# A change to a kernel

A Trainium2 kernel in Tile for eight cores. Each change is traced through the code before it is run; then its result is given, and at the end why.

## The inputs

From the reference program:

~~~python
kernel_name = 'mk_hybrid_d1_jaxref_r8_8d0e67'
~~~

The reference program's inputs, by name, type and shape, before any split over the cores:

~~~text
L0_attn_a_x: bfloat16 [1, 2048, 256]
L0_attn_a_Wq: bfloat16 [256, 256]
L0_attn_a_Wk: bfloat16 [64, 256]
L0_attn_a_Wv: bfloat16 [64, 256]
L0_attn_a_Wo: bfloat16 [256, 256]
L0_attn_a_bo: bfloat16 [256]
L0_attn_a_q_norm_w: bfloat16 [16]
L0_attn_a_k_norm_w: bfloat16 [16]
L0_attn_b_Wa: bfloat16 [256, 256]
L0_attn_b_Wx: bfloat16 [256, 256]
L0_attn_b_ba: bfloat16 [256]
L0_attn_b_bx: bfloat16 [256]
L0_attn_b_Lam: bfloat16 [256]
L0_ffn_gate_weight: bfloat16 [64, 256]
L0_ffn_Wg: bfloat16 [64, 176, 256]
L0_ffn_Wu: bfloat16 [64, 176, 256]
L0_ffn_Wd: bfloat16 [64, 256, 176]
L0_ffn_Sg: bfloat16 [352, 256]
L0_ffn_Su: bfloat16 [352, 256]
L0_ffn_Sd: bfloat16 [256, 352]
~~~

## The kernel

This version passes the check below. Parts that the changes do not touch are left out, as marked.

~~~python
import numpy as np
from concourse import mybir, bass
from concourse.kernels.custom_comms.mesh import tile_mesh_alltoall_device, tile_mesh_allgather_device
F32 = mybir.dt.float32
F16 = mybir.dt.float16
BF = mybir.dt.bfloat16
I16 = mybir.dt.int16
U32 = mybir.dt.uint32
AF = mybir.ActivationFunctionType
ALU = mybir.AluOpType
AX = mybir.AxisListType
ALL = [list(range(8))]
BIG = 30000.0
CHUNKS = ((0, 1), (1, 1), (2, 2), (4, 2), (6, 2))
def input_shard_spec():
    gh = ("core_b", "hbm")
    abh = ("core_a", "core_b", "hbm")
    return {
        "L0_attn_a_Wq": (gh, None),
        "L0_attn_a_Wk": (gh, None),
        "L0_attn_a_Wv": (gh, None),
        "L0_ffn_Wg": (abh, None, None),
        "L0_ffn_Wu": (abh, None, None),
        "L0_ffn_Wd": (abh, None, None),
    }
def _bf(a):
    return np.ascontiguousarray(a).astype(mybir.dt.np(BF))
def _tables():
    T = 2048
# ... lines 30 to 34 left out
    for pid in range(8):
# ... lines 36 to 49 left out
        lt = np.tile((np.arange(8) < pid).astype(np.float32), (128, 1))
        rows.append(np.concatenate([cos[tk].reshape(128, -1), sin[tk].reshape(128, -1), cos[tq].reshape(128, -1), sin[tq].reshape(128, -1), lt, 1 - lt], axis=1))
        masks.append(mb.reshape(128, 256))
    return np.stack(rows).astype(np.float32), _bf(np.stack(masks))
def _consts():
    p = np.arange(128)
# ... lines 56 to 65 left out
    io = np.tile(np.repeat(np.concatenate([np.arange(16), np.arange(6)]), 8).astype(np.float32), (128, 1))
# ... lines 67 to 72 left out
    ebase = np.tile(eb, (128, 1))
    f = np.concatenate([np.repeat(tok.reshape(128, 16), 8, axis=1), io, dm, ebase, np.eye(128)], axis=1).astype(np.float32)
    return _bf(np.eye(128)), _bf(np.concatenate([tri, ones, sh1, sh2], axis=1)), f
def kernel(tc, ins, outs):
    nc = tc.nc
    V, A, G, PE = nc.vector, nc.scalar, nc.gpsimd, nc.tensor
# ... lines 79 to 89 left out
    ENG = mybir.EngineType
    st = contextlib.ExitStack()
    with st:
        cp = st.enter_context(tc.tile_pool(name="cp", bufs=1))
        wn = st.enter_context(tc.tile_pool(name="wn", bufs=1))
        wp = st.enter_context(tc.tile_pool(name="wp", bufs=2))
        dr = st.enter_context(tc.tile_pool(name="dr", bufs=1, space=bass.MemoryType.DRAM))
        s = pid // 4
        x3 = x[0].rearrange("(j r i two) c -> two r i j c", r=2, i=64, two=2)
        xsb = cp.tile([128, 16, 256], BF, name="xsb")
        xsv = xsb[:].rearrange("p (j r) c -> p r j c", r=2)
        wqkv = cp.tile([96, 256], BF, name="wqkv")
        idb = cp.tile([128, 128], BF, name="idb")
# ... lines 103 to 106 left out
        for r in range(2):
            nc.sync.dma_start(out=xsv[0:64, r], in_=x3[bass.ds(par[1 - r], 1), r].rearrange("o i j c -> (o i) j c"))
            nc.scalar.dma_start(out=xsv[64:128, r], in_=x3[bass.ds(par[r], 1), r].rearrange("o i j c -> (o i) j c"))
        nc.gpsimd.dma_start(out=idb[:], in_=t_eye[:, :])
        tb = cp.tile([128, 400], F32, name="tb")
        nc.gpsimd.dma_start(out=tb[:], in_=t_core[bass.ds(pid, 1)].rearrange("o p c -> (o p) c"))
        nw = cp.tile([128, 32], BF, name="nw")
        nc.gpsimd.dma_start(out=nw[:, 0:16], in_=ins["L0_attn_a_q_norm_w"].rearrange("(o c) -> o c", o=1).broadcast_to([128, 16]))
        nc.gpsimd.dma_start(out=nw[:, 16:32], in_=ins["L0_attn_a_k_norm_w"].rearrange("(o c) -> o c", o=1).broadcast_to([128, 16]))
        cb = cp.tile([128, 512], BF, name="cb")
        nc.gpsimd.dma_start(out=cb[:], in_=t_cb[:, :])
        mbT = cp.tile([128, 2, 128], BF, name="mbT")
        nc.gpsimd.dma_start(out=mbT[:].rearrange("p r c -> p (r c)"), in_=t_mask[bass.ds(pid, 1)].rearrange("o p c -> (o p) c"))
        cs = cp.tile([128, 520], F32, name="cs")
        xres = cp.tile([128, 2, 256], BF, name="xres")
        o = 0
        def cut(n):
            nonlocal o
            r = cs[:, o : o + n]
            o += n
            return r
        tok_f, io_f, dmk, amk, ebase, idf = cut(128), cut(176), cut(8), cut(16), cut(64), cut(128)
        tri, ones, sh1, sh2 = (cb[:, 128 * i : 128 * i + 128] for i in range(4))
# ... lines 130 to 132 left out
        eps = cp.tile([128, 4], F32, name="eps")
        G.memset(eps[:, 0:1], 1e-5)
        G.memset(eps[:, 1:2], 0.25)
        nid = cp.tile([128, 128], BF, name="nid")
        G.tensor_scalar(out=nid[:], in0=idb[:], scalar1=-4096.0, scalar2=None, op0=ALU.mult)
        nat = st.enter_context(tc.tile_pool(name="nat", bufs=1))
        ogn = nat.tile([128, 3, 2, 256], BF, name="ogn")
        gwn = nat.tile([64, 256], BF, name="gwn")
        sgn = nat.tile([88, 2, 4, 256], BF, name="sgn")
        sdn = nat.tile([128, 2, 352], BF, name="sdn")
        gun = nat.tile([88, 2, 8, 2, 256], BF, name="gun")
        dn = nat.tile([128, 8, 2, 176], BF, name="dn")
        vecs = wn.tile([128, 8], BF, name="vecs")
        bo = wn.tile([128, 256], BF, name="bo")
        guT = wn.tile([128, 8, 2, 2, 2, 88], BF, name="guT")
        dT = wn.tile([88, 8, 2, 256], BF, name="dT")
        sgT = wn.tile([128, 2, 2, 4, 88], BF, name="sgT")
        sdT = wn.tile([88, 4, 256], BF, name="sdT")
        oT = wn.tile([128, 3, 2, 256], BF, name="oT")
        gwT = wn.tile([128, 2, 2, 64], BF, name="gwT")
        gws = nat.tile([64, 2, 256], BF, name="gws")
        gwm = nat.tile([64, 1], F32, name="gwm")
        tokt = cp.tile([128, 128], F16, name="tokt")
        tokh = tokt[:].rearrange("p (t e) -> p t e", e=8)
        iot = cp.tile([128, 176], I16, name="iot")
        dmh = cp.tile([128, 8], F16, name="dmh")
        io16, io6 = (t.rearrange("p (a e) -> p a e", e=8) for t in (iot[:, 0:128], iot[:, 128:176]))
        def weight_loads():
# ... lines 161 to 173 left out
            nc.sync.dma_start(out=cs[:], in_=t_cf[:, :])
            nc.sync.dma_start(out=xres[:], in_=x[0].rearrange("(d p s) c -> d p s c", d=8, p=128)[bass.ds(pid, 1)].rearrange("o p s c -> (o p) s c"))
        jobs = []
        for i in range(3):
# ... lines 178 to 187 left out
        vf = cp.tile([128, 6], F32, name="vf")
        ysb = cp.tile([128, 8, 64], F32, name="ysb")
        t0 = cp.tile([128, 2], F32, name="lt0")
        t1 = cp.tile([128, 2], F32, name="lt1")
        with tc.tile_pool(name="ap", bufs=1) as ap, tc.tile_pool(name="as", bufs=2) as asb:
            KT = ap.tile([128, 16, 128], BF, name="KT")
            QT = ap.tile([128, 2, 8, 128], BF, name="QT")
            vv = ap.tile([128, 16, 33], BF, name="vv")
            with tc.tile_pool(name="psP", bufs=8, space=bass.MemoryType.PSUM) as psP:
                def pps():
                    return psP.tile([128, 512], F32, name="p", tag="p")
                pvz = ap.tile([128, 396], BF, name="pvz")
                G.memset(pvz[:], 0.0)
                G.memset(vv[:, :, 16:17], 1.0)
                kaug = ap.tile([128, 16, 64], BF, name="kaug")
                qaug = ap.tile([128, 8, 2, 2, 64], BF, name="qaug")
                G.memset(kaug[:, :, 48:64], 0.0)
                G.memset(qaug[:, :, :, :, 48:64].rearrange("p j a b c -> p (j a b) c"), 0.0)
                def tables(n, cos_, sin_, wofs, nm):
                    w = nw[:, wofs : wofs + 16].rearrange("p (u f) -> p u f", u=2).unsqueeze(1).to_broadcast([128, n, 2, 8])
                    r = []
                    for k, tr in ((0, cos_), (1, sin_)):
                        t = ap.tile([128, n, 16], F32, name=f"{nm}tab{k}")
                        G.tensor_tensor(out=t[:].rearrange("p n (u f) -> p n u f", u=2), in0=tr.unsqueeze(2).to_broadcast([128, n, 2, 8]), in1=w, op=ALU.mult)
                        r.append(t)
                    return r
                rt_q = tables(8, cosq, sinq, 0, "q")
                rt_k = tables(16, cosk, sink, 16, "k")
                wm = ap.tile([96, 2], F32, name="wm")
# ... lines 217 to 220 left out
                wh = ap.tile([96, 2, 256], BF, name="wh")
                V.tensor_scalar(out=wh[:, 0], in0=wqkv[:], scalar1=wm[:, 1:2], scalar2=None, op0=ALU.add)
                V.scalar_tensor_tensor(out=wh[:, 1], in0=wqkv[:], scalar=wm[:, 1:2], in1=wh[:, 0], op0=ALU.add, op1=ALU.subtract)
                wT = ap.tile([128, 2, 2, 96], BF, name="wT")
# ... lines 225 to 230 left out
                xT = ap.tile([128, 2, 8, 2, 128], BF, name="xT")
                for r in range(2):
                    for q2_ in range(2):
# ... lines 234 to 238 left out
                        for ck in range(2):
                            A.copy(xT[:, ck, 4 * q2_ : 4 * q2_ + 4, r, :], ptb[:, ck * 512 : ck * 512 + 512].rearrange("p (b c) -> p b c", b=4))
                pkv = pps()
                kvv = pkv[:].rearrange("p (b c) -> p b c", c=32)
# ... lines 243 to 256 left out
                q2 = ap.tile([128, 32, 16], F32, name="q2")
                A.activation(out=q2[:].rearrange("p h c -> p (h c)"), in_=pq[:], func=AF.Square)
                kv = ap.tile([128, 16, 32], F32, name="kv")
                A.copy(kv[:].rearrange("p b c -> p (b c)"), pkv[:])
                k2 = ap.tile([128, 16, 16], F32, name="k2")
                G.tensor_tensor(out=k2[:], in0=kv[:, :, 0:16], in1=kv[:, :, 0:16], op=ALU.mult)
                bst = ap.tile([128, 16, 6], F32, name="bst")
# ... lines 264 to 266 left out
                dm_ = ap.tile([128, 16], F32, name="dm_")
                va = ap.tile([128, 16], F32, name="va")
# ... lines 269 to 272 left out
                std = ap.tile([128, 16], F32, name="std")
                A.activation(out=std[:], in_=va[:], func=AF.Sqrt, scale=1.0 / 256)
                stb = ap.tile([128, 16], BF, name="stb")
# ... lines 276 to 280 left out
                sq = ap.tile([128, 48], F32, name="sq")
                rt = ap.tile([128, 48], F32, name="rt")
                den = ap.tile([128, 48], F32, name="den")
# ... lines 284 to 294 left out
                rstd = ap.tile([128, 16], F32, name="rstd")
                V.reciprocal(rstd[:], std[:])
                def rope(E_, src, n, h, cw, sw, rinv, dst, second, lo, nm):
                    bc = lambda t: t[:].unsqueeze(2).to_broadcast([128, n, h, 16])
                    sv = src.rearrange("p n (h c) -> p n h c", h=h)
                    t1 = ap.tile([128, n, h, 16], F32, name=nm + "t1")
                    t2 = ap.tile([128, n, h, 16], F32, name=nm + "t2")
                    ro = ap.tile([128, n, h, 16], F32, name=nm + "ro")
# ... lines 303 to 310 left out
                    E_.tensor_copy(hi, ro[:])
                    A.copy(sec, ro[:])
                    E_.tensor_tensor(out=low, in0=ro[:], in1=hi, op=ALU.subtract)
                kdst = lambda c: kaug[:, :, 16 * c : 16 * c + 16].unsqueeze(2)
# ... lines 315 to 317 left out
                vn = ap.tile([128, 16, 16], F32, name="vn")
# ... lines 319 to 324 left out
                def kts(k8, pool_tile):
                    ptb = pool_tile[:].bitcast(BF)
                    for i in range(8):
                        for g in range(2):
                            PE.transpose(ptb[64 * g : 64 * g + 64, i * 128 : i * 128 + 128], kaug[:, 8 * k8 + i], idb[:])
                    return lambda eng: eng(KT[:, 8 * k8 : 8 * k8 + 8].rearrange("p b c -> p (b c)"), ptb)
                def qts(hp):
                    ptb = pps()[:].bitcast(BF)
                    for j in range(8):
                        PE.transpose(ptb[:, j * 128 : j * 128 + 128], qaug[:, j, hp].rearrange("p b c -> p (b c)"), idb[:])
                    V.tensor_copy(QT[:, hp].rearrange("p b c -> p (b c)"), ptb)
                qts(0)
                kts(0, pps())(A.copy)
                qts(1)
            QTf = QT[:].rearrange("p h j c -> p h (j c)")
            with tc.tile_pool(name="psA", bufs=2, space=bass.MemoryType.PSUM) as psA, tc.tile_pool(name="psV", bufs=1, space=bass.MemoryType.PSUM) as psV, \
                    tc.tile_pool(name="psM", bufs=1, space=bass.MemoryType.PSUM) as psM, tc.manual_schedule(engines={ENG.PE, ENG.Activation, ENG.DVE}):
                pv = [psV.tile([128, 396], F32, name=f"pv{i}") for i in range(3)]
# ... lines 343 to 353 left out
                NS = len(strips)
                sS, sT, sP = {}, {}, {}
                def do_qk(i):
                    b, hp, nh, c0, w = strips[i]
                    stl = psA.tile([128, 2, 512], F32, name="st", tag="st")
                    diag = c0 == 64 * b
                    ovs = [stl[:, g, 0 : nh * w].rearrange("p (h c) -> p h c", h=nh) for g in range(2)]
                    for g in range(2):
                        PE.matmul(ovs[g], lhsT=KT[64 * g : 64 * g + 64, b], rhs=QTf[64 * g : 64 * g + 64, hp : hp + nh, c0 : c0 + w], start=True, stop=not diag)
                    if diag:
                        for g in range(2):
                            PE.matmul(ovs[g][:, :, 0:64], lhsT=mbT[64 * g : 64 * g + 64, b % 2, :],
                                      rhs=idb[64 * g : 64 * g + 64, 64 * g : 64 * g + 64].unsqueeze(1).to_broadcast([64, nh, 64]), start=False, stop=True)
                    sS[i] = stl
                def do_tanh(i):
                    w = strips[i][2] * strips[i][4]
                    tt = asb.tile([128, 2, 512], F32, name="tt", tag="tt", bufs=3)
                    A.activation(out=tt[:, :, 0:w], in_=sS.pop(i)[:, :, 0:w], func=AF.Tanh, scale=1.0 / 200)
                    sT[i] = tt
                def do_exp(i):
                    w = strips[i][2] * strips[i][4]
                    pp = asb.tile([128, 1024], F32, name="pp", tag="pp", bufs=4)
                    A.activation(out=pp[:, 0 : 2 * w].rearrange("p (k c) -> p k c", k=2), in_=sT.pop(i)[:, :, 0:w], func=AF.Exp, scale=50.0)
                    pl = asb.tile([128, 1024], BF, name="pl", tag="pl", bufs=3)
                    hv = pp[:].bitcast(BF).rearrange("p (c two) -> p c two", two=2)[:, :, 1]
                    V.tensor_tensor(out=pl[:, 0 : 2 * w], in0=pp[:, 0 : 2 * w], in1=hv[:, 0 : 2 * w], op=ALU.subtract)
                    sP[i] = (hv, pl)
                def do_pv(i):
# ... lines 382 to 384 left out
                    for g in range(2):
                        for hh in range(nh):
                            c = c0
                            while c < c0 + w:
                                n = min(c - c % 128 + 128, c0 + w) - c
                                tiles.append((n, c % 128, c // 128, 2 * (hp + hh) + g, (g * nh + hh) * w + c - c0))
                                c += n
                    for n, r0, j, h, q in sorted(tiles, key=lambda t: t[:2]):
                        ov = pvv[j // 3][r0 : r0 + n, j % 3, h]
                        PE.matmul(ov, lhsT=hv[:, q : q + n], rhs=vv[:, b], start=False, stop=False, skip_group_check=True)
                        PE.matmul(ov[:, 0:17], lhsT=pl[:, q : q + n], rhs=vv[:, b, 0:17], start=False, stop=False, skip_group_check=True)
                def finalise(k):
                    j0, nj_ = 3 * k, (3, 3, 2)[k]
                    pj = pv[k][:, 0 : nj_ * 132].rearrange("p (a c) -> p a c", c=33)
                    rc = asb.tile([128, 12], F32, name="rc", tag="rc")
                    yl = asb.tile([128, 12, 16], F32, name="yl", tag="yl")
                    m = nj_ * 4
                    V.reciprocal(rc[:, 0:m], pj[:, :, 16])
                    V.tensor_copy(yl[:, 0:m], pj[:, :, 17:33])
                    V.tensor_tensor(out=yl[:, 0:m], in0=pj[:, :, 0:16], in1=yl[:, 0:m], op=ALU.add)
                    V.tensor_tensor(out=ysb[:, j0 : j0 + nj_].rearrange("p j (h c) -> p (j h) c", h=4), in0=yl[:, 0:m], in1=rc[:, 0:m].unsqueeze(2).to_broadcast([128, m, 16]), op=ALU.mult)
                def do_job(k):
                    items, npart, dst = jobs[k]
                    ptb = psM.tile([128, 512], F32, name="m", tag="m")[:].bitcast(BF)
                    c = 0
                    for a_ in items:
                        n = a_.shape[0]
                        PE.transpose(ptb[0:npart, c : c + n], a_, idb[0:n, 0:n])
                        c += n
                    return lambda: V.tensor_copy(dst, ptb[0:npart, 0:c])
                do_qk(0)
                do_tanh(0)
# ... lines 417 to 421 left out
                for i in range(NS):
# ... lines 423 to 448 left out
                    if i == 20:
                        kt1 = kts(1, psM.tile([128, 512], F32, name="m", tag="m"))
# ... lines 451 to 453 left out
                        nj += 1
                    if i >= 1:
                        do_pv(i - 1)
                do_pv(NS - 1)
                finalise(2)
                A.activation(out=t0[:], in_=t0[:], func=AF.Ln, bias=1.0)
                A.activation(out=eps[:, 2:3], in_=t0[:, 0:1], func=AF.Sqrt, scale=0.0)
                V.tensor_tensor(out=t0[:], in0=t0[:], in1=t1[:], op=ALU.add)
                V.tensor_scalar(out=t0[:], in0=t0[:], scalar1=-4.0, scalar2=None, op0=ALU.mult)
                V.tensor_scalar(out=vf[:, 0:4], in0=vf[:, 0:4], scalar1=0.5, scalar2=None, op0=ALU.mult)
                assert nj == len(jobs) and evac is None
        psX = st.enter_context(tc.tile_pool(name="psX", bufs=8, space=bass.MemoryType.PSUM))
        st.enter_context(tc.manual_schedule(engines={ENG.PE, ENG.Activation, ENG.DVE}))
        def xps():
            return psX.tile([128, 512], F32, name="x", tag="x")
        yin = cp.tile([128, 2, 256], F32, name="yin")
        tile_mesh_alltoall_device(tc, yin[:].rearrange("p s (g f) -> p (s g) f", g=4), ysb[:], replica_groups=ALL)
        FL = "p a b -> p (a b)"
        one1 = ones[0:1, 0:128]
        px = [xps() for _ in range(2)]
        po = [xps() for _ in range(2)]
        for oc in range(2):
            ocs = slice(oc * 128, oc * 128 + 128)
            PE.matmul(px[oc][:, 0:256].rearrange("p (s c) -> p s c", s=2), lhsT=bo[0:1, ocs], rhs=one1.unsqueeze(1).to_broadcast([1, 2, 128]), start=True, stop=False)
            for s_ in range(2):
                PE.matmul(px[oc][:, s_ * 128 : s_ * 128 + 128], lhsT=xres[:, s_, ocs], rhs=idb[:], start=False, stop=False)
        for s_ in range(2):
            PE.matmul(po[s_][:, 0:256], lhsT=one1, rhs=bo[0:1, :], start=True, stop=False)
            PE.matmul(po[s_][:, 0:256], lhsT=idb[:], rhs=xres[:, s_], start=False, stop=False)
        y2 = (wp.tile([128, 2, 2, 128], BF, name="yh"), wp.tile([128, 2, 2, 128], BF, name="yl_"))
        for ck in range(2):
            pt = xps()
            for s_ in range(2):
                PE.transpose(pt[:, s_ * 128 : s_ * 128 + 128], yin[:, s_, ck * 128 : ck * 128 + 128], idf)
            pv2 = pt[:, 0:256].rearrange("p (s c) -> p s c", s=2)
            A.copy(y2[0][:, ck], pv2)
            V.tensor_tensor(out=y2[1][:, ck], in0=pv2, in1=y2[0][:, ck], op=ALU.subtract)
        x1T = (cp.tile([128, 2, 2, 128], BF, name="x1Th"), cp.tile([128, 2, 2, 128], BF, name="x1Tl"))
        x1 = cp.tile([128, 2, 256], F32, name="x1")
        for ck, h, oc in ((0, 0, 0), (0, 0, 1), (0, 1, 0), (0, 1, 1), (1, 0, 0), (1, 1, 0), (1, 0, 1), (1, 1, 1)):
            PE.matmul(px[oc][:, 0:256], lhsT=oT[:, 0, ck, oc * 128 : oc * 128 + 128], rhs=y2[h][:, ck].rearrange("p s c -> p (s c)"), start=False, stop=(ck + h == 2))
        def po_mm(s_):
            for ck in range(2):
                for h in range(2):
                    PE.matmul(po[s_][:, 0:256], lhsT=y2[h][:, ck, s_], rhs=oT[:, 0, ck], start=False, stop=(ck + h == 2))
        po_mm(0)
        for oc in range(2):
            pv2 = px[oc][:, 0:256].rearrange("p (s c) -> p s c", s=2)
            A.copy(x1T[0][:, oc], pv2)
            V.tensor_tensor(out=x1T[1][:, oc], in0=pv2, in1=x1T[0][:, oc], op=ALU.subtract)
        class Norm:
            def __init__(self, xi, pool, nm, out, rout):
                self.xi, self.out, self.r = xi, out, rout
                self.bs = pool.tile([128, 6], F32, name=nm + "bs")
                self.m2 = pool.tile([128, 2], F32, name=nm + "mv")
            def stats(self):
                V.bn_stats(out=self.bs[:], in_=self.xi)
                V.bn_aggr(out=self.m2[:], in_=self.bs[:])
                A.activation(out=self.r, in_=self.m2[:, 1:2], func=AF.Sqrt, bias=eps[:, 0:1])
            def apply(self):
                V.reciprocal(self.r, self.r)
                V.tensor_scalar(out=self.out, in0=self.xi, scalar1=self.m2[:, 0:1], scalar2=self.r, op0=ALU.subtract, op1=ALU.mult)
        def moe(xi, gT, natural, precise, L, mp, sink, mid):
            rdt = F32 if precise else BF
            W = 2 if precise else 1
            pg = xps()
            for s_ in range(2):
                n = 0
# ... lines 522 to 525 left out
            xl = mp.tile([128, 2, 256], F32, name=L + "xl")
            rs = mp.tile([128, 2], F32, name=L + "rs")
            nrm = [Norm(xi[:, s_], mp, f"{L}n{s_}", xl[:, s_], rs[:, s_ : s_ + 1]) for s_ in range(2)]
            natural()
            lgp = pg[:, 0:128].rearrange("p (s g e) -> p s g e", s=2, g=8)
            gm = mp.tile([128, 2, 8], F32, name=L + "gm")
            g8 = mp.tile([128, 2, 8], F32, name=L + "g8")
            gk = mp.tile([128, 2, 8], F32, name=L + "gk")
            ml = mp.tile([128, 2, 8, 8], F32, name=L + "ml")
            t8 = mp.tile([128, 2, 8], F32, name=L + "t8")
            mks = mp.tile([128, 8, 24], BF, name=L + "mks")
# ... lines 537 to 546 left out
            ms = mp.tile([128, 8, 8], BF, name=L + "ms")
            G.tensor_copy(ms[:], mks[:, :, 16:24])
            lg = mp.tile([128, 2, 64], F32, name=L + "lg")
            A.copy(lg[:].rearrange("p s e -> p (s e)"), pg[:, 0:128])
            for n_ in nrm:
                n_.stats()
            for n_ in nrm:
                n_.apply()
            xr = xl
            if not precise:
                xr = mp.tile([128, 2, 256], BF, name=L + "xr")
                A.copy(xr[:], xl[:])
            mE = mp.tile([128, 8, 24], BF, name=L + "mE")
            mA = mp.tile([128, 8, 64], BF, name=L + "mA")
            xd = dr.tile([2048, 256], rdt, name=L + "xd")
            with tc.collective(replica_groups=ALL, shared_outs=[mE[:], mA[:], xd[:]], sems=3) as cc:
                r0, r1, r2 = cc.sems
                i0 = cc.remote_dma_broadcast_einops(mE[:], mks[:], remote_sem=r0, rearrange="R p S f -> S p R f")
                i1 = cc.remote_dma_broadcast_einops(mA[:], ms[:].rearrange("p d e -> p (d e)"), remote_sem=r1, repeat="R p f -> S p R f")
                i2 = cc.remote_dma_broadcast_einops(xd[:].rearrange("(R p s) c -> p R (s c)", p=128, s=2), xr[:].rearrange("p s c -> p (s c)"), remote_sem=r2, repeat="R p f -> S p R f")
                cc.wait_inc(r0, i0, acquire=[mE[:]])
                cc.wait_inc(r1, i1, acquire=[mA[:]])
                cc.wait_inc(r2, i2, acquire=[xd[:]])
            xs = [mp.tile([128, 2, 256], BF, name=f"{L}xs{h}") for h in range(W)]
            hs = mp.tile([88, 4, 256], F32, name=L + "hs")
            hsh = [mp.tile([88, 4, 256], BF, name=f"{L}hsh{h}") for h in range(W)]
            acc = mp.tile([128, 2, 256], F32, name=L + "acc")
            sps = {}
            def sh_rows():
                pt = xps()
                pvx = pt[:] if precise else pt[:].bitcast(BF)[:, 0:512]
                for ck in range(2):
                    for s_ in range(2):
                        c = (ck * 2 + s_) * 128
                        PE.transpose(pvx[:, c : c + 128], xr[:, s_, ck * 128 : ck * 128 + 128], idf if precise else idb[:])
                A.copy(xs[0][:].rearrange(FL), pvx)
                sps["x"] = pvx
            def sh_rows_lo():
                pvx = sps.pop("x")
                if precise:
                    V.tensor_tensor(out=xs[1][:].rearrange(FL), in0=pvx, in1=xs[0][:].rearrange(FL), op=ALU.subtract)
            def sh_up(k):
                sps[k] = xps()
                for i in range(2):
                    n = 0
                    for ck in range(2):
                        for t in xs:
                            PE.matmul(sps[k][0:88, i * 256 : i * 256 + 256], lhsT=sgT[:, ck, i, k], rhs=t[:, ck], start=(n == 0), stop=(n == 2 * W - 1))
                            n += 1
                A.activation(out=hs[:, k], in_=sps[k][0:88, 0:256], func=AF.Silu)
            def sh_mul(k):
                p = sps.pop(k)
                if precise:
                    V.tensor_tensor(out=hs[:, k], in0=p[0:88, 256:512], in1=hs[:, k], op=ALU.mult)
                    A.copy(hsh[0][:, k], hs[:, k])
                else:
                    V.tensor_tensor(out=hsh[0][:, k], in0=p[0:88, 256:512], in1=hs[:, k], op=ALU.mult)
            def sh_lo(k):
                if precise:
                    V.tensor_tensor(out=hsh[1][:, k], in0=hs[:, k], in1=hsh[0][:, k], op=ALU.subtract)
            def sh_down(s_):
                pso = xps()
                n = 0
                for k in range(4):
                    for t in hsh:
                        PE.matmul(pso[:, 0:256], lhsT=t[:, k, s_ * 128 : s_ * 128 + 128], rhs=sdT[:, k], start=(n == 0), stop=(n == 4 * W - 1))
                        n += 1
                V.tensor_tensor(out=acc[:, s_], in0=pso[:, 0:256], in1=xi[:, s_], op=ALU.add)
            pp_ = xps()
            pos = pp_[:, 0:144].rearrange("p (s d e) -> p s d e", s=2, d=9)
            msE = mE[:, :, 16:24]
            PE.matmul(pos[:, :, 0:8], lhsT=tri, rhs=msE.unsqueeze(1).to_broadcast([128, 2, 8, 8]), start=True, stop=False, skip_group_check=True)
            for d in range(8):
                PE.matmul(pos[:, :, d + 1 : 9], lhsT=ones, rhs=msE[:, d].unsqueeze(1).unsqueeze(1).to_broadcast([128, 2, 8 - d, 8]), start=False, stop=False, skip_group_check=True)
            PE.matmul(pos[:, 1, 0:8], lhsT=idb[:], rhs=mE[:, :, 0:8], start=False, stop=False, skip_group_check=True)
            PE.matmul(pos[:, 0, 0:8], lhsT=nid[:], rhs=mE[:, :, 0:8], start=False, stop=False, skip_group_check=True)
            PE.matmul(pos[:, 1, 0:8], lhsT=nid[:], rhs=mE[:, :, 8:16], start=False, stop=True, skip_group_check=True)
            sh_rows()
            c1 = mp.tile([128, 8], F32, name=L + "c1")
            w_ = mp.tile([128, 2, 8, 8], F32, name=L + "w_")
            la = mp.tile([128, 2, 8, 8], F32, name=L + "la")
            z_ = mp.tile([128, 2, 8, 8], F32, name=L + "z_")
            V.tensor_scalar(out=c1[:], in0=pos[:, 0, 8], scalar1=-4097.0, scalar2=None, op0=ALU.add)
            V.tensor_scalar(out=w_[:], in0=pos[:, :, 0:8], scalar1=4096.0, scalar2=None, op0=ALU.add)
            V.tensor_tensor(out=la[:], in0=pos[:, :, 0:8], in1=c1[:].unsqueeze(1).unsqueeze(1).to_broadcast([128, 2, 8, 8]), op=ALU.is_equal)
            V.scalar_tensor_tensor(out=z_[:], in0=w_[:], scalar=95.0, in1=w_[:], op0=ALU.is_ge, op1=ALU.add)
            V.tensor_scalar(out=la[:], in0=la[:], scalar1=-16384.0, scalar2=16479.0, op0=ALU.mult, op1=ALU.add)
            ci = mp.tile([128, 16, 8], I16, name=L + "ci")
            ai = mp.tile([128, 16, 8], I16, name=L + "ai")
            bi = mp.tile([128, 16, 8], I16, name=L + "bi")
            V.tensor_tensor(out=ci[:], in0=z_[:].rearrange("p s d e -> p (s d) e"), in1=la[:].rearrange("p s d e -> p (s d) e"), op=ALU.min)
            V.tensor_scalar(out=bi[:], in0=ci[:], scalar1=4, scalar2=None, op0=ALU.logical_shift_right)
            V.tensor_scalar(out=ai[:], in0=ci[:], scalar1=15, scalar2=None, op0=ALU.bitwise_and)
            oA = mp.tile([128, 16, 16, 8], F16, name=L + "oA")
            oB = mp.tile([128, 16, 6, 8], F16, name=L + "oB")
            V.tensor_tensor(out=oB[:], in0=bi[:].unsqueeze(2).to_broadcast([128, 16, 6, 8]), in1=io6.unsqueeze(1).to_broadcast([128, 16, 6, 8]), op=ALU.is_equal)
            V.tensor_tensor(out=oA[:, 0:8], in0=ai[:, 0:8].unsqueeze(2).to_broadcast([128, 8, 16, 8]), in1=io16.unsqueeze(1).to_broadcast([128, 8, 16, 8]), op=ALU.is_equal)
            V.tensor_tensor(out=oB[:], in0=oB[:], in1=tokh.unsqueeze(2).to_broadcast([128, 16, 6, 8]), op=ALU.mult)
            V.tensor_tensor(out=oA[:, 8:16], in0=ai[:, 8:16].unsqueeze(2).to_broadcast([128, 8, 16, 8]), in1=io16.unsqueeze(1).to_broadcast([128, 8, 16, 8]), op=ALU.is_equal)
            sh_rows_lo()
            pi = xps()
            for t in range(16):
                PE.matmul(pi[:, 0:48], lhsT=oA[:, t].rearrange("p a e -> p (a e)"), rhs=oB[:, t].rearrange("p b e -> p (b e)"), start=(t == 0), stop=(t == 15))
            im = mp.tile([128, 6, 8], F32, name=L + "im")
            V.tensor_tensor(out=im[:], in0=pi[:, 0:48].rearrange("p (b e) -> p b e", e=8), in1=dmk.unsqueeze(1).to_broadcast([128, 6, 8]), op=ALU.mult)
            ir = mp.tile([128, 6], F32, name=L + "ir")
            V.tensor_reduce(out=ir[:], in_=im[:], axis=AX.X, op=ALU.add)
            iq = mp.tile([128, 6, 16], F16, name=L + "iq")
            V.tensor_tensor(out=iq[:], in0=ir[:].unsqueeze(2).to_broadcast([128, 6, 16]), in1=amk.unsqueeze(1).to_broadcast([128, 6, 16]), op=ALU.mult)
            pz = xps()
            PE.matmul(pz[0:96, 0:8], lhsT=iq[:].rearrange("p b a -> p (b a)"), rhs=dmh[:], start=True, stop=True)
            ix = mp.tile([96, 8], U32, name=L + "ix")
            V.tensor_copy(ix[:], pz[0:96, 0:8])
            xg = [mp.tile([96, 256], rdt, name=f"{L}xg{e}") for e in range(8)]
            for e in range(8):
                nc.gpsimd.indirect_dma_start(out=xg[e][:], out_offset=None, in_=xd[:], in_offset=bass.IndirectOffsetOnAxis(ap=ix[:, e : e + 1], axis=0))
            for k in range(2):
                sh_up(k)
            for k in range(2):
                sh_mul(k)
                sh_lo(k)
            od = dr.tile([6144, 256], rdt, name=L + "od")
            xeT = [mp.tile([128, 8, 2, 96], BF, name=f"{L}xe{h}") for h in range(W)]
            def rows(e):
                pt = xps()
                pvx = pt[:, 0:192] if precise else pt[:].bitcast(BF)[:, 0:192]
                for ck in range(2):
                    PE.transpose(pvx[:, ck * 96 : ck * 96 + 96], xg[e][:, ck * 128 : ck * 128 + 128], (idf if precise else idb[:])[0:96, 0:96])
                A.copy(xeT[0][:, e].rearrange(FL), pvx)
                if precise:
                    V.tensor_tensor(out=xeT[1][:, e].rearrange(FL), in0=pvx, in1=xeT[0][:, e].rearrange(FL), op=ALU.subtract)
            def up(e):
                pgu = xps()
                for i in range(2):
                    for k in range(2):
# ... lines 682 to 687 left out
                hf = wp.tile([88, 192], F32, name=L + "hf", tag="hf", bufs=3)
                A.activation(out=hf[:], in_=pgu[0:88, 0:192], func=AF.Silu)
                hh = wp.tile([88, 192], BF, name=L + "hh", tag="hh", bufs=3)
                if not precise:
                    V.tensor_tensor(out=hh[:], in0=pgu[0:88, 192:384], in1=hf[:], op=ALU.mult)
                    return [hh]
                hl = wp.tile([88, 192], BF, name=L + "hl", tag="hl", bufs=3)
                V.tensor_tensor(out=hf[:], in0=pgu[0:88, 192:384], in1=hf[:], op=ALU.mult)
                V.tensor_copy(hh[:], hf[:])
                V.tensor_tensor(out=hl[:], in0=hf[:], in1=hh[:], op=ALU.subtract)
                return [hh, hl]
            with tc.collective(replica_groups=ALL, shared_outs=[od[:]], sems=len(CHUNKS)) as cc:
                incs = []
# ... lines 701 to 703 left out
                for ch, (e0, ne) in enumerate(CHUNKS):
                    oe = mp.tile([96, ne, 256], rdt, name=f"{L}oe{ch}")
                    for e in range(e0, e0 + ne):
                        if e < 6:
                            rows(e + 2)
                        if e < 7:
                            hts[e + 1] = up(e + 1)
                        pd = xps()
                        n = 0
                        for k in range(2):
                            for t in hts[e]:
                                PE.matmul(pd[0:96, 0:256], lhsT=t[:, k * 96 : k * 96 + 96], rhs=dT[:, e, k], start=(n == 0), stop=(n == 2 * W - 1))
                                n += 1
                        A.copy(oe[:, e - e0], pd[0:96, 0:256])
                    odv = od[768 * e0 : 768 * (e0 + ne)].rearrange("(R e p) c -> p R e c", R=8, e=ne)
                    incs.append(cc.remote_dma_broadcast_einops(odv, oe[:], remote_sem=cc.sems[ch], repeat="R p e c -> S p R e c"))
                for ch, (e0, ne) in enumerate(CHUNKS):
                    cc.wait_inc(cc.sems[ch], incs[ch], acquire=[od[768 * e0 : 768 * (e0 + ne)]])
            cm = mp.tile([128, 8, 64], BF, name=L + "cm")
            V.tensor_tensor(out=cm[:], in0=mA[:], in1=ltd.unsqueeze(2).to_broadcast([128, 8, 64]), op=ALU.mult)
            for k in range(2, 4):
                sh_up(k)
            pc = xps()
            PE.matmul(pc[:, 0:64], lhsT=tri, rhs=ms[:].rearrange("p d e -> p (d e)"), start=True, stop=False)
            for d in range(8):
                PE.matmul(pc[:, 0:64], lhsT=ones, rhs=cm[:, d], start=False, stop=(d == 7))
            sh_lo(0)
            sh_lo(1)
            for k in range(2, 4):
                sh_mul(k)
                sh_lo(k)
            sh_down(0)
            sh_down(1)
            pr = mp.tile([128, 2, 64], F32, name=L + "pr")
            V.tensor_copy(pr[:, 0], pc[:, 0:64])
            V.tensor_tensor(out=pr[:, 1].rearrange("p (d e) -> p d e", d=8), in0=pc[:, 0:64].rearrange("p (d e) -> p d e", d=8), in1=mks[:, :, 0:8], op=ALU.add)
            V.tensor_scalar(out=pr[:], in0=pr[:], scalar1=95.0, scalar2=None, op0=ALU.min)
            V.tensor_tensor(out=pr[:], in0=pr[:], in1=ebase.unsqueeze(1).to_broadcast([128, 2, 64]), op=ALU.add)
            V.tensor_tensor(out=pr[:].rearrange("p s (d e) -> p s d e", d=8), in0=pr[:].rearrange("p s (d e) -> p s d e", d=8), in1=mkv, op=ALU.mult)
            r8 = mp.tile([128, 2, 8], F32, name=L + "r8")
            for s_ in range(2):
                V.max(out=r8[:, s_], in_=pr[:, s_])
            rw = mp.tile([128, 2, 6], U32, name=L + "rw")
            V.tensor_scalar(out=rw[:], in0=r8[:, :, 0:6], scalar1=-1.0, scalar2=None, op0=ALU.add)
            nm_ = mp.tile([128, 2], F32, name=L + "nm")
            V.scalar_tensor_tensor(out=nm_[:], in0=g8[:, :, 0], scalar=-1.0, in1=rs[:], op0=ALU.mult, op1=ALU.mult)
            ex = mp.tile([128, 2, 64], F32, name=L + "ex")
            es = mp.tile([128, 2], F32, name=L + "es")
# ... lines 752 to 754 left out
            oh = mp.tile([128, 2, 6, 64], F32, name=L + "oh")
            wk = mp.tile([128, 2, 6], F32, name=L + "wk")
# ... lines 757 to 763 left out
            for s_ in range(2):
                for k in range(6):
                    cgs[s_, k] = mp.tile([128, 256], rdt, name=f"{L}cg{k}{s_}")
                    nc.gpsimd.indirect_dma_start(out=cgs[s_, k][:], out_offset=None, in_=od[:], in_offset=bass.IndirectOffsetOnAxis(ap=rw[:, s_, k : k + 1], axis=0))
            for s_ in range(2):
                for k in range(6):
# ... lines 770 to 773 left out
        x2t = cp.tile([128, 2, 256], F32, name="x2t")
        x3t = cp.tile([128, 2, 256], F32, name="x3t")
        x4 = cp.tile([128, 2, 256], BF, name="x4")
        lp = st.enter_context(tc.tile_pool(name="lr", bufs=1))
        xl = lp.tile([128, 2, 256], F32, name="Lxl")
        rs = lp.tile([128, 2], F32, name="Lrs")
        xTf = lp.tile([128, 2, 128, 2], F32, name="LxTf")
        x2T = lp.tile([128, 2, 128, 2], F32, name="x2T")
        xTs = (lp.tile([128, 2, 2, 128], BF, name="LxTh"), lp.tile([128, 2, 2, 128], BF, name="LxTl"))
        TM = "p a b c -> p a (b c)"
        nrm = [Norm(x2t[:, s_], lp, f"L{s_}", xl[:, s_], rs[:, s_ : s_ + 1]) for s_ in range(2)]
        pgl = []
        def lr_raw(s_):
            pt = xps()
            for ck in range(2):
                PE.transpose(pt[:, ck * 128 : ck * 128 + 128], x2t[:, s_, ck * 128 : ck * 128 + 128], idf)
            A.copy(x2T[:, :, :, s_], pt[:, 0:256].rearrange("p (a b) -> p a b", a=2))
        def lr_rows(s_):
            pt = xps()
            for ck in range(2):
                PE.transpose(pt[:, ck * 128 : ck * 128 + 128], xl[:, s_, ck * 128 : ck * 128 + 128], idf)
            pv2 = pt[:, 0:256].rearrange("p (a b) -> p a b", a=2)
            A.copy(xTs[0][:, :, s_], pv2)
            V.tensor_tensor(out=xTs[1][:, :, s_], in0=pv2, in1=xTs[0][:, :, s_], op=ALU.subtract)
            A.copy(xTf[:, :, :, s_], pv2)
        def lr_gate(s_):
            if not pgl:
                pgl.extend(xps() for _ in range(4))
            for oc in range(2):
                for i in range(2):
                    n = 0
                    for ck in range(2):
                        for t in xTs:
                            PE.matmul(pgl[oc * 2 + i][:, s_ * 128 : s_ * 128 + 128], lhsT=oT[:, 1 + i, ck, oc * 128 : oc * 128 + 128], rhs=t[:, ck, s_], start=(n == 0), stop=(n == 3))
                            n += 1
        mid = [nrm[0].stats, nrm[0].apply, lambda: lr_rows(0), lambda: lr_raw(0), lambda: lr_gate(0)]
        def natural1():
            po_mm(1)
            for s_ in range(2):
                A.copy(x1[:, s_], po[s_][:, 0:256])
        with tc.tile_pool(name="m1", bufs=1) as mp:
            moe(x1, [lambda ck, s_, t=t: t[:, ck, s_] for t in x1T], natural1, True, "A", mp, x2t, mid)
        x3T = (cp.tile([128, 2, 256], BF, name="x3Th"), cp.tile([128, 2, 256], BF, name="x3Tl"))
        nrm[1].stats()
        A.activation(out=eps[:, 3:4], in_=eps[:, 0:1], func=AF.Tanh)
# ... lines 819 to 822 left out
        ga = lp.tile([128, 2, 2, 256], F32, name="ga")
        aa = lp.tile([128, 2, 256], F32, name="aa")
        a2 = lp.tile([128, 2, 256], F32, name="a2")
        uu = lp.tile([128, 2, 256], F32, name="uu")
        ha = lp.tile([128, 4, 256], F32, name="ha")
        z = lp.tile([128, 256], F32, name="zz")
        G.memset(z[:], 0.0)
        def tanh_gate(oc, i):
            A.activation(out=ga[:, oc, i].rearrange("p (b c) -> p c b", c=2), in_=pgl[oc * 2 + i][:, 0:256].rearrange("p (c b) -> p c b", c=2), func=AF.Tanh, scale=0.5, bias=vf[:, 2 * i + oc : 2 * i + oc + 1])
        for oc in range(2):
            tanh_gate(oc, 0)
# ... lines 834 to 845 left out
        sd = lp.tile([128, 4], F32, name="sd")
        V.tensor_copy(sd[:], ha[:, :, 255])
        sr = lp.tile([128, 8, 4], F32, name="sr")
        tile_mesh_allgather_device(tc, sr[:], sd[:], "R p f -> S p R f", replica_groups=ALL)
        V.tensor_tensor(out=ha[:, 2:4], in0=ha[:, 2:4], in1=x2T[:].rearrange(TM), op=ALU.add)
        sm = lp.tile([128, 4, 8], F32, name="sm")
# ... lines 852 to 854 left out
        cr = lp.tile([128, 2, 8], F32, name="cr")
        x3f = lp.tile([128, 2, 256], F32, name="x3f")
        for oc in range(2):
            V.tensor_tensor_scan(out=cr[:, oc], data0=sm[:, oc], data1=sm[:, 2 + oc], initial=0.0, op0=ALU.mult, op1=ALU.add)
        for oc in range(2):
            V.scalar_tensor_tensor(out=x3f[:, oc], in0=ha[:, oc], scalar=cr[:, oc, 7:8], in1=ha[:, 2 + oc], op0=ALU.mult, op1=ALU.add)
            A.copy(x3T[0][:, oc], x3f[:, oc])
        for oc in range(2):
            V.tensor_tensor(out=x3T[1][:, oc], in0=x3f[:, oc], in1=x3T[0][:, oc], op=ALU.subtract)
        def natural2():
            for s_ in range(2):
                pt = xps()
                for ck in range(2):
                    PE.transpose(pt[:, ck * 128 : ck * 128 + 128], x3f[:, ck].rearrange("p (b c) -> p b c", c=2)[:, :, s_], idf)
                A.copy(x3t[:, s_], pt[:, 0:256])
        with tc.tile_pool(name="m2", bufs=1) as mp:
            moe(x3t, [lambda ck, s_, t=t: t[:, ck].rearrange("p (b c) -> p b c", c=2)[:, :, s_] for t in x3T], natural2, False, "B", mp, x4, [])
        fin = [cp.tile([128, 8, 256], BF, name=f"fin{s_}") for s_ in range(2)]
        ov = out[0].rearrange("(R p s) c -> s p R c", p=128, s=2)
        with tc.collective(replica_groups=ALL, shared_outs=[f[:] for f in fin], sems=2) as cc:
            fi = [cc.remote_dma_broadcast_einops(fin[s_][:], x4[:, s_], remote_sem=cc.sems[s_], repeat="R p f -> S p R f") for s_ in range(2)]
            for s_ in range(2):
                cc.wait_inc(cc.sems[s_], fi[s_], acquire=[fin[s_][:]])
        for s_ in range(2):
            nc.sync.dma_start(out=ov[s_][:, 0:4], in_=fin[s_][:, 0:4])
            nc.scalar.dma_start(out=ov[s_][:, 4:8], in_=fin[s_][:, 4:8])
~~~

## The check

Each version is built for the chip and then run in the instruction-level simulator with its race detector on. The run must end, and the outputs must be finite and agree with the reference within bounds. A version can fail by a data race, a semaphore race, a deadlock, NaN or inf, wrong values, a read of memory that it has not written, or a refusal by the build. The simulator fills memory that was never written with NaN and refuses most reads of bytes that still belong to an earlier tile. Tile gives a tile its slot at its first write; tiles of one tag take their slots in the order in which the code first writes them, while other ready work may be reordered; a deadlock over slots is found when the kernel is built. The race detector takes semaphore waits and drains, with what follows from them, as order. Queue order serves between TensorE's matmuls and transposes, except in the row-tile case below; on another engine it does not order a compute instruction's write after an earlier compute instruction's read, whatever the distance. It also counts as data races, when nothing orders them, two engines on one PSUM bank and 32-partition quadrant, reads included; two matmuls from different row tiles of one tiling mode into one bank and quadrant; and two Pool instructions in which different Q7 cores both read or both write the same 16 partitions, the cores being counted from each operand's start partition. A wait on an engine's compute instruction covers its earlier compute instructions. Most reads of SBUF or PSUM bytes last written under another tensor's name are refused, padding included.

## Change 1, to the kernel above

~~~diff
--- before.py
+++ after.py
@@ -462,16 +462,19 @@
                 V.tensor_scalar(out=t0[:], in0=t0[:], scalar1=-4.0, scalar2=None, op0=ALU.mult)
                 V.tensor_scalar(out=vf[:, 0:4], in0=vf[:, 0:4], scalar1=0.5, scalar2=None, op0=ALU.mult)
                 assert nj == len(jobs) and evac is None
-        psX = st.enter_context(tc.tile_pool(name="psX", bufs=8, space=bass.MemoryType.PSUM))
+        psX = st.enter_context(tc.tile_pool(name="psX", bufs=4, space=bass.MemoryType.PSUM))
+        psS = st.enter_context(tc.tile_pool(name="psS", bufs=4, space=bass.MemoryType.PSUM))
         st.enter_context(tc.manual_schedule(engines={ENG.PE, ENG.Activation, ENG.DVE}))
         def xps():
             return psX.tile([128, 512], F32, name="x", tag="x")
+        def sps_():
+            return psS.tile([128, 512], F32, name="s", tag="s")
         yin = cp.tile([128, 2, 256], F32, name="yin")
         tile_mesh_alltoall_device(tc, yin[:].rearrange("p s (g f) -> p (s g) f", g=4), ysb[:], replica_groups=ALL)
         FL = "p a b -> p (a b)"
         one1 = ones[0:1, 0:128]
-        px = [xps() for _ in range(2)]
-        po = [xps() for _ in range(2)]
+        px = [sps_() for _ in range(2)]
+        po = [sps_() for _ in range(2)]
         for oc in range(2):
             ocs = slice(oc * 128, oc * 128 + 128)
             PE.matmul(px[oc][:, 0:256].rearrange("p (s c) -> p s c", s=2), lhsT=bo[0:1, ocs], rhs=one1.unsqueeze(1).to_broadcast([1, 2, 128]), start=True, stop=False)
@@ -555,18 +558,21 @@
             xr = xl
             if not precise:
                 xr = mp.tile([128, 2, 256], BF, name=L + "xr")
-                A.copy(xr[:], xl[:])
+                for s_ in range(2):
+                    A.copy(xr[:, s_], xl[:, s_])
             mE = mp.tile([128, 8, 24], BF, name=L + "mE")
             mA = mp.tile([128, 8, 64], BF, name=L + "mA")
             xd = dr.tile([2048, 256], rdt, name=L + "xd")
-            with tc.collective(replica_groups=ALL, shared_outs=[mE[:], mA[:], xd[:]], sems=3) as cc:
-                r0, r1, r2 = cc.sems
+            with tc.collective(replica_groups=ALL, shared_outs=[mE[:], mA[:], xd[:]], sems=4) as cc:
+                r0, r1, *r2 = cc.sems
                 i0 = cc.remote_dma_broadcast_einops(mE[:], mks[:], remote_sem=r0, rearrange="R p S f -> S p R f")
                 i1 = cc.remote_dma_broadcast_einops(mA[:], ms[:].rearrange("p d e -> p (d e)"), remote_sem=r1, repeat="R p f -> S p R f")
-                i2 = cc.remote_dma_broadcast_einops(xd[:].rearrange("(R p s) c -> p R (s c)", p=128, s=2), xr[:].rearrange("p s c -> p (s c)"), remote_sem=r2, repeat="R p f -> S p R f")
+                xdv = xd[:].rearrange("(R p s) c -> s p R c", p=128, s=2)
+                i2 = [cc.remote_dma_broadcast_einops(xdv[s_], xr[:, s_], remote_sem=r2[s_], repeat="R p f -> S p R f") for s_ in range(2)]
                 cc.wait_inc(r0, i0, acquire=[mE[:]])
                 cc.wait_inc(r1, i1, acquire=[mA[:]])
-                cc.wait_inc(r2, i2, acquire=[xd[:]])
+                for s_ in range(2):
+                    cc.wait_inc(r2[s_], i2[s_], acquire=[xdv[s_]])
             xs = [mp.tile([128, 2, 256], BF, name=f"{L}xs{h}") for h in range(W)]
             hs = mp.tile([88, 4, 256], F32, name=L + "hs")
             hsh = [mp.tile([88, 4, 256], BF, name=f"{L}hsh{h}") for h in range(W)]
@@ -586,7 +592,7 @@
                 if precise:
                     V.tensor_tensor(out=xs[1][:].rearrange(FL), in0=pvx, in1=xs[0][:].rearrange(FL), op=ALU.subtract)
             def sh_up(k):
-                sps[k] = xps()
+                sps[k] = sps_()
                 for i in range(2):
                     n = 0
                     for ck in range(2):
@@ -637,13 +643,14 @@
             V.tensor_tensor(out=ci[:], in0=z_[:].rearrange("p s d e -> p (s d) e"), in1=la[:].rearrange("p s d e -> p (s d) e"), op=ALU.min)
             V.tensor_scalar(out=bi[:], in0=ci[:], scalar1=4, scalar2=None, op0=ALU.logical_shift_right)
             V.tensor_scalar(out=ai[:], in0=ci[:], scalar1=15, scalar2=None, op0=ALU.bitwise_and)
+            sh_rows_lo()
             oA = mp.tile([128, 16, 16, 8], F16, name=L + "oA")
             oB = mp.tile([128, 16, 6, 8], F16, name=L + "oB")
             V.tensor_tensor(out=oB[:], in0=bi[:].unsqueeze(2).to_broadcast([128, 16, 6, 8]), in1=io6.unsqueeze(1).to_broadcast([128, 16, 6, 8]), op=ALU.is_equal)
             V.tensor_tensor(out=oA[:, 0:8], in0=ai[:, 0:8].unsqueeze(2).to_broadcast([128, 8, 16, 8]), in1=io16.unsqueeze(1).to_broadcast([128, 8, 16, 8]), op=ALU.is_equal)
             V.tensor_tensor(out=oB[:], in0=oB[:], in1=tokh.unsqueeze(2).to_broadcast([128, 16, 6, 8]), op=ALU.mult)
             V.tensor_tensor(out=oA[:, 8:16], in0=ai[:, 8:16].unsqueeze(2).to_broadcast([128, 8, 16, 8]), in1=io16.unsqueeze(1).to_broadcast([128, 8, 16, 8]), op=ALU.is_equal)
-            sh_rows_lo()
+            sh_up(0)
             pi = xps()
             for t in range(16):
                 PE.matmul(pi[:, 0:48], lhsT=oA[:, t].rearrange("p a e -> p (a e)"), rhs=oB[:, t].rearrange("p b e -> p (b e)"), start=(t == 0), stop=(t == 15))
@@ -660,11 +667,8 @@
             xg = [mp.tile([96, 256], rdt, name=f"{L}xg{e}") for e in range(8)]
             for e in range(8):
                 nc.gpsimd.indirect_dma_start(out=xg[e][:], out_offset=None, in_=xd[:], in_offset=bass.IndirectOffsetOnAxis(ap=ix[:, e : e + 1], axis=0))
-            for k in range(2):
+            for k in range(1, 3):
                 sh_up(k)
-            for k in range(2):
-                sh_mul(k)
-                sh_lo(k)
             od = dr.tile([6144, 256], rdt, name=L + "od")
             xeT = [mp.tile([128, 8, 2, 96], BF, name=f"{L}xe{h}") for h in range(W)]
             def rows(e):
@@ -721,15 +725,14 @@
                     cc.wait_inc(cc.sems[ch], incs[ch], acquire=[od[768 * e0 : 768 * (e0 + ne)]])
             cm = mp.tile([128, 8, 64], BF, name=L + "cm")
             V.tensor_tensor(out=cm[:], in0=mA[:], in1=ltd.unsqueeze(2).to_broadcast([128, 8, 64]), op=ALU.mult)
-            for k in range(2, 4):
-                sh_up(k)
+            sh_up(3)
             pc = xps()
             PE.matmul(pc[:, 0:64], lhsT=tri, rhs=ms[:].rearrange("p d e -> p (d e)"), start=True, stop=False)
             for d in range(8):
                 PE.matmul(pc[:, 0:64], lhsT=ones, rhs=cm[:, d], start=False, stop=(d == 7))
             sh_lo(0)
             sh_lo(1)
-            for k in range(2, 4):
+            for k in range(4):
                 sh_mul(k)
                 sh_lo(k)
             sh_down(0)
@@ -798,7 +801,7 @@
             A.copy(xTf[:, :, :, s_], pv2)
         def lr_gate(s_):
             if not pgl:
-                pgl.extend(xps() for _ in range(4))
+                pgl.extend(sps_() for _ in range(4))
             for oc in range(2):
                 for i in range(2):
                     n = 0
~~~

### Trace

1. The hunks, in order.
 - PSUM pools: `psX` drops from 8 to 4 bufs, and a new `psS` has 4 bufs with tag "s". `px` and `po` move to `psS`.
 - Row send: the bf16 `xr` copy becomes two copies, one per `s_`. The collective goes from 3 to 4 semaphores, and `xd` is sent and acquired in two halves.
 - `sh_up(k)` takes its bank from `psS`.
 - `sh_rows_lo()` moves ahead of the `oA`/`oB` one-hots, and `sh_up(0)` is added before `pi`.
 - After the gathers, `sh_up` runs for k = 1, 2. The loop of `sh_mul`/`sh_lo` over k = 0, 1 is removed.
 - After the expert collective only `sh_up(3)` is called. The `sh_mul`/`sh_lo` loop becomes `range(4)`, and `sh_lo(0)`, `sh_lo(1)` stay above it.
 - `pgl` takes its four tiles from `psS`.

2. PSUM space. One [128, 512] F32 tile is 2048 bytes, which the Trainium skill's PSUM page gives as one bank of eight per partition. 4 + 4 = 8 banks. The attention pools held 2x2 + 3 + 1 = 8, and their `with` closes before `psX` opens. The space fits.

3. Can the `psS` ring deadlock? The first writes are px0, px1, po0, po1, which fill 4 slots. Inside `moe` "A", `sh_up(0)` needs a fifth.
 - px0's last reads are the `x1T` copy and subtract, both traced before `moe`.
 - `natural1` runs `po_mm(1)` and `A.copy(x1[:, s_], po[s_][:, 0:256])` before `sh_up(0)`.
 - `sh_up(0)`, `sh_up(1)` and `sh_up(2)` therefore reuse px0, px1 and po0, and `sh_up(3)` reuses po1. All are released by instructions earlier in engine order.
 - Each `sps[k]` is held until `sh_mul(k)`, so four are live at once in four slots.
 - `sh_down` uses `xps`, not `psS`, so no fifth "s" tile is asked for.

 `pgl` then needs four. `mid` is passed into `moe`; where it is called is left out, but its first entry takes the stats of `x2t`, the sink of `moe`, which needs `acc` from `sh_down`. All `sh_mul` come earlier. In "B" the `sh_up` calls need the `pgl` banks, which are read by the tanh gates before that `moe`. This ring turns.

4. Can the 4-slot `psX` ring stall? In `moe` the order of first writes is `pg`, `pp_`, the `sh_rows` tile, `pi`, `pz`. `pz` takes `pg`'s bank; `lg` is copied from `pg` earlier, and the other `pg` readers among the printed lines come earlier too. `rows` takes the next bank, that of `pp_`, whose readers are `c1`, `w_` and `la`. The `sh_rows` bank is released by `sh_rows_lo()`, ahead of `pi`. In the chunk loop a middle trip, e = 3, asks for `rows(5)`, `up(4)`, `pd`: three tiles, each drained by A or V work traced right with it. No cycle shows in the printed lines.

5. Row send halves. `xdv` is `s p R c`, so `xdv[s_]` is [128, 8, 256], and `xr[:, s_]` repeated over R gives the same sizes. `cc.sems` yields r0, r1 and a list of two, and each semaphore meets one increment and one wait. The two halves cover rows 2p and 2p+1 of each block, so `xd` is whole after both waits, before `indirect_dma_start(... in_=xd[:])`. The two `A.copy` calls cover both halves of `xr`. Nothing arises here.

6. Early `sh_up(0)`. It reads `xs[0]`, written by `A.copy(xs[0]...)` in `sh_rows`, and for "A" `xs[1]`, written in `sh_rows_lo()`. Both are traced before it. `sps.pop("x")` happens once, and its key does not clash with 0..3. It writes `hs[:, 0]` through Silu. All its operands have writers.

7. The removed block. Before the change, `sh_mul(0)`, `sh_lo(0)`, `sh_mul(1)`, `sh_lo(1)` ran ahead of the experts. The later `sh_lo(0)`, `sh_lo(1)` only recomputed the same low parts. With the block gone, what do those two calls read? In `moe` "A", `precise` is True, so `sh_lo(0)` issues `V.tensor_tensor(out=hsh[1][:, k], in0=hs[:, k], in1=hsh[0][:, k], op=ALU.subtract)` with k = 0.
 - `hs[:, 0]` holds the Silu result of `sh_up(0)`, so `in0` is written.
 - `hsh[0]` is created as `mp.tile([88, 4, 256], BF, name=f"{L}hsh{h}")`. Its only writer in the precise branch is `A.copy(hsh[0][:, k], hs[:, k])` inside `sh_mul(k)`.
 - The first `sh_mul` call is now in `for k in range(4)`, below `sh_lo(0)` and `sh_lo(1)`.

8. Could reordering put the writer first? `sh_lo(0)` runs on V and the writer on A, both under `manual_schedule` for PE, Activation and DVE. The copy also reads `hs[:, 0]` after `V.tensor_tensor(out=hs[:, k], in0=p[0:88, 256:512], ...)` in `sh_mul(0)`, which is itself behind `sh_lo(0)` on V. The dependency recorded runs from read to later write. So the read of 88 partitions x 256 bf16 always precedes any write of `hsh[0]`. Its bytes are either never written or last written by tiles of the closed attention pools under other names; both are refused.

9. Do wrong values follow? The loop later runs `sh_mul(0)` and `sh_lo(0)`, which overwrite `hsh[1][:, 0]` before `sh_down`. The stale result is thus dead, and the final numbers would be right. The read itself remains, once for k = 0 and once for k = 1, on every core. In "B" `sh_lo` does nothing because `precise` is False.

10. Other places. `sh_mul(k)` pops `sps[0..3]`, all set by `sh_up`. `sh_down` reads all four k after the loop. `pc` uses `xps`, and its readers follow.

11. Weighing. The only fault found is certain on every schedule: `sh_lo(0)` in the first `moe` reads `hsh[0][:, 0]` ahead of its first write. Because a tile gets its slot at its first write, the build could conceivably stop there instead. The likelier outcome is a refused read of memory this tile has not written, met before any comparison of values.

Verdict before the run: it reads memory that it has not written, or goes out of bounds (chance of passing: 3 in 100).

### Result

The version read memory that it had not written, or went out of bounds.

~~~text
concourse.bass_interp.WorkerFailure: Worker process crashed during simulation: 1 (exit code 1), 2 (exit code 1), 3 (exit code 1), 4 (exit code 1), 5 (exit code 1), 6 (exit code 1), 7 (exit code 1), 8 (exit code 1)
Worker 1 raised RuntimeError: Attempt to read data for sbuf tensor Ahsh0_1969 (id: 249) accessed memory that's potentially conflicting with
- kt2_406 (line 301, id: 67)
- kro_407 (line 302, id: 68)
~~~

## Trying a fix

Step 7 found this fault. Worker 1's refused tensor, `Ahsh0_1969` (id 249), is its `hsh[0]`; `kt2_406` (id 67) and `kro_407` (id 68), named as conflicting, are rope tiles of the closed attention pool. A repair must keep every `sh_lo(k)` behind its `sh_mul(k)`.

~~~diff
--- before.py
+++ after.py
@@ -731,6 +731,4 @@
             for d in range(8):
                 PE.matmul(pc[:, 0:64], lhsT=ones, rhs=cm[:, d], start=False, stop=(d == 7))
-            sh_lo(0)
-            sh_lo(1)
             for k in range(4):
                 sh_mul(k)
~~~

The loop over four k already calls `sh_mul(k)` and then `sh_lo(k)`, so each half of `hsh` is written before it is read, and `sh_down` still finds all four k. Nothing is allocated anew. What remains is what the refused read may have hidden: the row send in two halves, and the acquires of `xd` by strided halves. Both look sound in the printed code, so a pass is likely. Chance of passing: 88 in 100.

The patched version passed the check.

The run confirms that removing the two early calls suffices, with the rings and the halved send of `xd` in place; the patched version was not run on a chip. The patch cures the fault: the stale reads are gone, and the loop still computes each low part. It gives up no part of the change. The hunks were run only together, so none is proven alone.

## Why change 1 failed

The deciding rule is the stated check: most reads of bytes last written under another tensor's name are refused, the read by `sh_lo(0)` among them. Before the change, the early `sh_mul(0)` and `sh_mul(1)` wrote the parts of `hsh[0]` that these two calls read.

On a chip (not run) the stale result in `hsh[1]` would be overwritten by the loop's `sh_lo(0)`, `sh_lo(1)` before `sh_down` reads it, so the printed code shows no harm to the output: only the checker objects.

The trace in hindsight. The forecast of the failure was right. Step 7 decided it by asking which line writes `hsh[0]` before the retained `sh_lo(0)`; step 8 closed the escape through reordering. Both hold. Step 4 gives one order of first writes for both calls of `moe`, and it does not hold for "B": there `natural2` asks `xps()` for two `pt` tiles between `pg` and `pp_`, and `sh_rows_lo()` reads nothing, so `A.copy(xs[0][:].rearrange(FL), pvx)` is the last reader of the `sh_rows` bank. The message settles step 8's open choice between never-written bytes and bytes of the closed pools: it was the latter. It also settles step 11's doubt that the build might stop first, since the failure came during simulation. Step 3 rested partly on where `mid` is called and on the readers of `pgl[1]` and `pgl[3]`, and step 4 on lines of `up` and lines just before the chunk loop, which are left out; the patched version keeps those rings and passed.

To carry over. When a block that first writes a tile is removed or merged into a later loop, check each retained reader between the old place and the new one for a writer under that tile's name.
